# A change to a kernel

A Trainium2 kernel in raw Bass. Each change is traced through the code before it is run; then its result is given, and at the end why.

## The inputs

From the reference program:

~~~python
kernel_name = 'mk_adj_preln_d1_adj_r2_351932'
_drawn_inputs = setup_inputs
def setup_inputs(seed: int=0):
    np.random.seed(seed)
    _w = jnp.asarray
    def _rec_inputs():
        import jax
        import jax.numpy as jnp
        _gk = jax.random.key(seed)
        x = 0.0001732 + 1 * jax.random.normal(jax.random.fold_in(_gk, 1), (5120, 64), jnp.float32)
        _w = (1.0 + jnp.arange(5120, dtype=jnp.float32)) ** (-0.5)
        _w = _w / _w.mean()
        _pij = jnp.clip(0.00078125 * _w[:, None] * _w[None, :], 0.0, 1.0)
        _a = jax.random.uniform(jax.random.fold_in(_gk, 2), (5120, 5120)) < _pij
        _af = _a.astype(jnp.float32)
        _af = _af * jax.random.uniform(jax.random.fold_in(_gk, 3), (5120, 5120), jnp.float32, 0.05, 0.02)
        adj = _af
        return (x, adj)
    x, adj = _rec_inputs()
    def _L0_gnn_setup():
        import jax, jax.numpy as jnp
        import numpy as np
        N_USERS = 2048
        N_ITEMS = 3072
        EMB = 64
        LN_EPS = 1e-05
        key = jax.random.key(seed)
        ks = jax.random.split(key, 10)
        N = N_USERS + N_ITEMS
        ego = jax.random.normal(ks[0], (N, EMB), jnp.float32)
        adj = (jax.random.uniform(ks[1], (N, N), jnp.float32) < 0.01).astype(jnp.float32) * 0.02
        xav = float(np.sqrt(6.0 / (EMB + EMB)))
        W_u = jax.random.uniform(ks[2], (EMB, EMB), jnp.float32, -xav, xav)
        W_i = jax.random.uniform(ks[3], (EMB, EMB), jnp.float32, -xav, xav)
        diag_u = jax.random.uniform(ks[4], (N_USERS,), jnp.float32, 0.99, 1.01)
        diag_i = jax.random.uniform(ks[5], (N_ITEMS,), jnp.float32, 0.99, 1.01)
        par_u = jax.random.uniform(ks[6], (2,), jnp.float32, 0.0, 0.99)
        par_i = jax.random.uniform(ks[7], (2,), jnp.float32, 0.0, 0.99)
        ln_gamma = jnp.ones((EMB,), jnp.float32)
        ln_beta = jnp.zeros((EMB,), jnp.float32)
        return {'ego_embeddings': ego, 'adj': adj, 'W_u': W_u, 'diag_u': diag_u, 'par_u': par_u, 'W_i': W_i, 'diag_i': diag_i, 'par_i': par_i, 'ln_gamma': ln_gamma, 'ln_beta': ln_beta}
    _L0_gnn_all = _L0_gnn_setup()
    _L0_gnn_in = {k: v for k, v in _L0_gnn_all.items() if k in ('W_u', 'diag_u', 'par_u', 'W_i', 'diag_i', 'par_i', 'ln_gamma', 'ln_beta')}
    del _L0_gnn_all
    return {'x': x, 'adj': adj, 'L0_gnn_W_u': _L0_gnn_in['W_u'], 'L0_gnn_diag_u': _L0_gnn_in['diag_u'], 'L0_gnn_par_u': _L0_gnn_in['par_u'], 'L0_gnn_W_i': _L0_gnn_in['W_i'], 'L0_gnn_diag_i': _L0_gnn_in['diag_i'], 'L0_gnn_par_i': _L0_gnn_in['par_i'], 'L0_gnn_ln_gamma': _L0_gnn_in['ln_gamma'], 'L0_gnn_ln_beta': _L0_gnn_in['ln_beta']}
def setup_inputs(seed=0):
    import zlib
    import numpy as np
    out = dict(_drawn_inputs(seed))
    spreads = {'L0_gnn_ln_gamma': (1.0, 0.2), 'L0_gnn_ln_beta': (0.0, 0.1)}
    factors = {'L0_gnn_diag_u': 8.0, 'L0_gnn_W_i': 2.924, 'L0_gnn_diag_i': 8.0}
    for name, (base, spread) in spreads.items():
        noise = np.random.default_rng([zlib.crc32(name.encode()), seed]).standard_normal(out[name].shape)
        drawn = base * np.exp(spread * noise) if base else spread * noise
        out[name] = jnp.asarray(drawn.astype(out[name].dtype))
    for name, factor in factors.items():
        out[name] = (out[name] * factor).astype(out[name].dtype)
    return out
~~~

## The kernel

This version passes the check below. Parts that the changes do not touch are left out, as marked.

~~~python
import itertools
from contextlib import ExitStack
import concourse.bass as bass
from concourse import mybir
P = 128
N = 5120
D = 64
N_USERS = 2048
Q = 32
QUADRANTS = P // Q
ROWS = 1024
GROUPS = N // ROWS
GT = ROWS // P
HALF = GT // 2
WIDE = 256
PANELS = N // WIDE
LAST = PANELS - 1
BLOCKS = WIDE // P
STRIPS = WIDE // Q
TURNED = GROUPS - 1
LOADED = GROUPS - 1
TILES = N // P
USER_GROUPS = N_USERS // ROWS
BANK = 512
WEIGHTS = TILES + 4
GAMMA = WEIGHTS + 2 * P
SMALL = GAMMA + 2 * D + 1
UNITS = ((0, 4), (4, 8), (8, 16), (16, 24), (24, 32), (32, 40))
LATER = len(UNITS)
PAIRED = 4
QUADS = 4
EARLY = 2
WARM = 4
LN_EPS = 1e-5
F32 = mybir.dt.float32
ALU = mybir.AluOpType
ACT = mybir.ActivationFunctionType
AX = mybir.AxisListType
def gnn_layer(nc, x, small, adj_rows, adj_cols, adj_last, out):
    ctx = ExitStack()
    with ctx:
        def sb(name, shape):
            return ctx.enter_context(nc.sbuf_tensor(name, shape, F32))
        def ps(name, shape):
            return ctx.enter_context(nc.psum_tensor(name, shape, F32))
        def sem(name):
            return ctx.enter_context(nc.semaphore(name))
        natural = sb("natural", [P, 2, GROUPS, GT, WIDE])
# ... lines 49 to 54 left out
        smalls = sb("smalls", [P, SMALL])
# ... lines 56 to 60 left out
        wdiag = smalls[:, WEIGHTS:GAMMA].rearrange("p (n c) -> p n c", n=2)
        eps = sb("eps", [P, 1])
        idle = sb("idle", [P, 1])
        centred = sb("centred", [P, HALF, GT, D])
        squares = sb("squares", [P, 2, GT, D])
        scaled = sb("scaled", [P, 2, GT, D])
        h_in = strips[:, 1].rearrange("p c m t i -> p (c m t i)")[:, 0:TILES * D].rearrange("p (t d) -> p t d", d=D)
        total = sb("total", [P, 2, GT])
        var = sb("var", [P, 2, GT])
        rstd = sb("rstd", [P, 2, GT])
        rstd_diag = sb("rstd_diag", [P, 2, GT])
        across = sb("across", [P, 2, BANK])
        last_cols = natural[:, 0].rearrange("p m t c -> p m (t c)").rearrange("p m (s b c) -> p m s b c", s=2, b=BLOCKS)
        h_across = natural[:, 1, 0].rearrange("p t c -> p (t c)").rearrange("p (m k q i) -> p m k q i", m=TURNED,
                                                                            k=HALF, q=QUADRANTS)
        t_total = sb("t_total", [Q, STRIPS])
        t_high = sb("t_high", [D, WIDE])
        t_sum = sb("t_sum", [D, WIDE])
        t = centred.rearrange("p a (b u) d -> p a b u d", b=BLOCKS)
        h_acc = ps("h_acc", [P, GROUPS, BANK])
        t_acc = ps("t_acc", [P, 2, BANK])
        s_x = [sem(f"s_x{u}") for u in range(LATER)]
        s_small = sem("s_small")
        s_norm = sem("s_norm")
        s_natural = [[sem(f"s_natural{a}{m}") for m in range(GROUPS)] for a in range(2)]
# ... lines 86 to 91 left out
        s_ones = sem("s_ones")
# ... lines 93 to 107 left out
        s_res = sem("s_res")
        s_first = sem("s_first")
        s_strips = sem("s_strips")
        s_t_high = sem("s_t_high")
        s_t_sum = sem("s_t_sum")
        s_t_turned = sem("s_t_turned")
        s_t_total = sem("s_t_total")
        s_t_part = sem("s_t_part")
        s_t = sem("s_t")
        s_loaded_done = sem("s_loaded_done")
        s_strips_done = sem("s_strips_done")
# ... lines 119 to 131 left out
        s_o_done = sem("s_o_done")
        s_out = sem("s_out")
        def pairs(eng, pair):
            with eng.Fori(1, QUADS) as i:
                for c in range(2):
                    pair(4 * i + 2 * c, 2 * i + c, c)
            pair(LAST - 3, LAST // 2 - 1, 0)
        def firsts(g, m):
            return GROUPS * g + m + 1
        def firsts_pair(half, m):
            return 2 * (GROUPS * half + m + 1)
        def t_place(c, a):
            return c, slice(WIDE * a, WIDE * (a + 1))
        def t_single(g, a):
            return 1 - a if g >= LAST - 1 else a, slice(0, WIDE)
        def firsts_0(g, m):
            if g == 0:
                return (2, 4, 5, 6, 7)[m]
            return (1, 3, 8, 9, 10)[m]
        def part_bank(m):
            return (t_acc[:, 0], t_acc[:, 1], h_acc[:, 0], h_acc[:, 1])[m]
# ... lines 153 to 167 left out
        def rows_of(m):
            return slice(GT * m, GT * (m + 1))
# ... lines 170 to 177 left out
        def centred_of(u):
            lo, hi = UNITS[u]
            at = lo // GT % HALF
            return centred[:, at, lo % GT:lo % GT + hi - lo]
        def by_tile(v):
            return v.unsqueeze(2).to_broadcast([P, v.shape[1], D])
        block = ctx.enter_context(nc.Block())
        @block.sync
        def _(sp):
            def load_x(u):
                sp.dma_start(xs[:, unit(u), :], x[:, unit(u), :]).then_inc(s_x[u], 16)
            def load_natural(g, m):
                sp.dma_start(natural[:, g % 2, m].rearrange("p t c -> p (t c)"),
                             adj_rows[g, m]).then_inc(s_natural[g % 2][m], 16)
            def load_cols(g):
                sp.dma_start(cols[:, g % 2].rearrange("p s b c -> p (s b c)"),
                             adj_cols[g]).then_inc(s_cols[g % 2], 16)
# ... lines 195 to 202 left out
            for g in range(2):
                for m in (2, 3, 4):
                    load_natural(g, m)
            sp.dma_start(smalls[:, GAMMA:SMALL], small[:, GAMMA:SMALL]).then_inc(s_norm, 16)
            load_cols(0)
            def refill(g, m):
                if g < 4:
                    sp.wait_ge(s_first, firsts_0(g - 2, m))
                elif g < PAIRED + 2:
                    sp.wait_ge(s_first, firsts(g - 2, m))
                else:
                    sp.wait_ge(s_first, firsts_pair(g // 2 - 1, m))
                if m < TURNED:
                    sp.wait_ge(s_strips, TURNED * (g - 2) + m + 1)
                load_natural(g, m)
            def refill_cols(g):
                sp.wait_ge(s_loaded_done, g - 1)
                load_cols(g)
            for g in range(2, PAIRED + 2):
# ... lines 222 to 224 left out
                    load_cols(1)
                if g < PAIRED:
                    refill_cols(g)
            for g in range(PAIRED + 2, PANELS, 2):
                if g == PAIRED + 2:
                    for m in range(EARLY):
                        for a in range(2):
                            refill(g + a, m)
                    for a in range(2):
                        refill_cols(g - 2 + a)
                else:
                    for m in range(EARLY):
                        refill(g, m)
                    refill_cols(g - 2)
                    if g < LAST - 1:
                        for m in range(EARLY):
                            refill(g + 1, m)
                    refill_cols(g - 1)
                if g < LAST - 1:
                    for ms in ((2, 3), (4,)):
                        for a in range(2):
                            for m in ms:
                                refill(g + a, m)
                else:
                    for m in range(EARLY, GROUPS):
                        refill(g, m)
                    for m in range(GROUPS):
                        refill(g + 1, m)
            refill_cols(LAST - 1)
            for m in range(TURNED):
                sp.wait_ge(s_first, firsts(LAST - 1, m))
                sp.wait_ge(s_strips, TURNED * (LAST - 1) + m + 1)
                sp.dma_start(natural[:, 0, m].rearrange("p t c -> p (t c)"),
                             adj_last[m]).then_inc(s_natural[0][m], 16)
            sp.wait_ge(s_loaded_done, LAST - 1)
            load_cols(LAST)
            for m in range(TURNED):
                sp.wait_ge(s_o_added, m + 1)
                sp.dma_start(out[:, rows_of(m), :], xs[:, rows_of(m), :]).then_inc(s_out, 16)
            for part in range(2):
# ... lines 265 to 268 left out
        def _(pool):
# ... lines 270 to 280 left out
            for m in range(GROUPS):
                pool.wait_ge(s_e, LATER)
                nc.gpsimd.tensor_tensor(xs[:, rows_of(m), :], xs[:, rows_of(m), :], h_in[:, rows_of(m), :],
                                        ALU.add).then_inc(s_res_part, 1)
            pool.wait_ge(s_norm, 16)
            pool.wait_ge(s_t_part, 2)
            for m in range(GROUPS):
                pool.wait_ge(s_res_part, m + 1)
                nc.gpsimd.tensor_tensor(xs[:, rows_of(m), :], xs[:, rows_of(m), :],
                                        beta_s.unsqueeze(1).to_broadcast([P, GT, D]),
                                        ALU.add).then_inc(s_res, 1)
            pool.wait_ge(s_ones_zero, 1)
            pool.wait_ge(s_res, GROUPS)
            for d in range(2):
                nc.gpsimd.memset(ones[D * d:D * (d + 1), d:d + 1], 1.0).then_inc(s_ones, 1)
            pool.wait_ge(s_ones, 2)
            for m in range(LOADED):
                pool.wait_ge(s_o_scaled, m + 1)
                if m < LOADED - 1:
                    nc.gpsimd.tensor_tensor(scaled[:, m % 2], scaled[:, m % 2],
# ... lines 301 to 306 left out
        def _(act):
# ... lines 308 to 311 left out
            def square(u):
                act.wait_ge(s_centred, u + 1)
                if u >= 2:
                    act.wait_ge(s_var, u - 1)
                nc.scalar.activation(of(squares, u), centred_of(u), ACT.Square).then_inc(s_squares, 1)
# ... lines 317 to 320 left out
            def positive(u):
                act.wait_ge(s_turned, u + 1)
                if u >= 2:
                    act.wait_ge(s_dhw, u - 1)
                lo, hi = UNITS[u]
                nc.scalar.activation(across[:, u % 2, 0:(hi - lo) * D], unit_bank(u),
                                     ACT.Relu).then_inc(s_positive, 1)
            def layer_input(u):
                act.wait_ge(s_rstd, u + 1)
                for n, k in enumerate(range(*UNITS[u])):
                    last = nc.scalar.activation(h_in[:, k], centred_of(u)[:, n], ACT.Relu,
                                                scale=rstd[:, u % 2, n:n + 1])
                last.then_inc(s_h, 1)
            def keep_t_high(g, place, done):
                bank, columns = place
                act.wait_ge(s_first, done)
                if not (isinstance(g, int) and g == 0):
                    act.wait_ge(s_t_sum, g)
                nc.scalar.copy(t_high[:], t_acc[D:2 * D, bank, columns]).then_inc(s_t_high, 1)
            def spread_t(g, a):
                act.wait_ge(s_t_part, g + 1)
                for q in range(1, QUADRANTS):
                    part = t[Q * q:Q * (q + 1), a]
                    nc.scalar.copy(part[:, :, 0:QUADRANTS - q], t[0:Q, a, :, q:QUADRANTS])
                    last = nc.scalar.copy(part[:, :, QUADRANTS - q:QUADRANTS], t[0:Q, a, :, 0:q])
                last.then_inc(s_t, 1)
            def step(g, a, half):
                keep_t_high(g, t_single(g, a), firsts(g, GROUPS - 1))
                spread_t(g, a)
            def pair(g, half, c):
                for a in range(2):
                    keep_t_high(g + a, t_place(c, a), firsts_pair(half, GROUPS - 1))
                    spread_t(g + a, a)
            square(0)
            positive(0)
            square(1)
# ... lines 357 to 379 left out
                spread_t(g, g)
            for g in range(2, PAIRED):
                step(g, g % 2, g // 2)
            pairs(act, pair)
            for a in range(2):
                step(LAST - 1 + a, a, LAST // 2)
            def square_out(m):
                n = LATER + m
                act.wait_ge(s_o_turned, m + 1)
                act.wait_ge(s_var, n - 1)
                nc.scalar.activation(squares[:, n % 2], out_bank(m).rearrange("p (k d) -> p k d", d=D),
                                     ACT.Square).then_inc(s_squares, 1)
                std(n)
            act.wait_ge(s_strips_last, 1)
            for half in range(2):
                nc.scalar.copy(*strips_across(half, 0)).then_inc(s_o_low, 1)
# ... lines 396 to 406 left out
        def _(dve):
            def row_sums(u):
                dve.wait_ge(s_x[u], 16)
                nc.vector.tensor_reduce(of(total, u), xs[:, unit(u), :], AX.X, ALU.add).then_inc(s_total, 1)
# ... lines 411 to 420 left out
            def inverse_deviation(n, tiles=GT):
                dve.wait_ge(s_std, n + 1)
                if 2 <= n < LATER:
                    dve.wait_ge(s_h, n - 1)
                nc.vector.reciprocal(rstd[:, n % 2, 0:tiles], var[:, n % 2, 0:tiles]).then_inc(s_rstd, 1)
                dve.wait_ge(s_rstd, n + 1)
                return by_tile(rstd[:, n % 2, 0:tiles])
# ... lines 428 to 442 left out
            def turn_strips(g, a, half, m):
                dve.wait_ge(s_natural[a][m], 16 * (half + 1))
                if isinstance(g, int) and g == 1 and m == 0:
                    dve.wait_ge(s_res_part, GROUPS)
                if not (isinstance(g, int) and g < 2):
                    dve.wait_ge(s_strips_done, g - 1)
                nc.vector.transpose(strips[:, a, :, m].rearrange("p c t i -> p t c i"),
                                    natural[:, a, m].rearrange("p t (c j) -> p t c j", j=Q)).then_inc(s_strips, 1)
            def keep_t(g, a, place):
                dve.wait_ge(s_t_high, g + 1)
                if not (isinstance(g, int) and g == 0):
                    dve.wait_ge(s_t_part, g)
                bank, columns = place
                nc.vector.tensor_tensor(t_sum[:], t_acc[0:D, bank, columns], t_high[:], ALU.add).then_inc(s_t_sum, 1)
                dve.wait_ge(s_t_sum, g + 1)
                if not (isinstance(g, int) and g < PAIRED):
                    dve.wait_ge(s_loaded_done, g - 1)
                for d in range(D // Q):
                    last = nc.vector.transpose(t[0:Q, a, :, :, Q * d:Q * (d + 1)],
                                               t_sum[Q * d:Q * (d + 1), :].rearrange("p (b u j) -> p b u j", b=BLOCKS,
                                                                                     j=Q))
                last.then_inc(s_t_turned, 1)
                rows = t[0:Q, a].rearrange("p b u d -> p (b u) d")
                dve.wait_ge(s_t_turned, g + 1)
                nc.vector.tensor_reduce(t_total[:], rows, AX.X, ALU.add).then_inc(s_t_total, 1)
                dve.wait_ge(s_t_total, g + 1)
                nc.vector.scalar_tensor_tensor(rows, t_total[:].unsqueeze(2).to_broadcast([Q, STRIPS, D]), -1.0 / D,
                                               rows, ALU.mult, ALU.add).then_inc(s_t_part, 1)
            def step(g, a, half):
                for m in range(TURNED):
                    turn_strips(g, a, half, m)
                keep_t(g, a, t_single(g, a))
            def pair(g, half, c):
                for a in range(2):
                    for m in range(TURNED):
                        turn_strips(g + a, a, half, m)
                for a in range(2):
                    keep_t(g + a, a, t_place(c, a))
            def deviation(u):
                inverse_deviation(u, UNITS[u][1] - UNITS[u][0])
            row_sums(0)
# ... lines 484 to 531 left out
            keep_t(1, 1, t_single(1, 1))
            for g in range(2, PAIRED):
                step(g, g % 2, g // 2)
            pairs(dve, pair)
            for m in range(TURNED):
                turn_strips(LAST - 1, 0, LAST // 2, m)
            keep_t(LAST - 1, 0, t_single(LAST - 1, 0))
            keep_t(LAST, 1, t_single(LAST, 1))
            dve.wait_ge(s_strips_last, 1)
            for half in range(2):
                nc.vector.tensor_copy(*strips_across(half, 2)).then_inc(s_o_high, 1)
            dve.wait_ge(s_norm, 16)
            gamma_rows = gamma_s.unsqueeze(1).to_broadcast([P, GT, D])
# ... lines 545 to 592 left out
        def _(pe):
# ... lines 594 to 619 left out
            def first(g, a, half, m, ks=range(HALF)):
                if ks[0] == 0:
                    pe.wait_ge(s_natural[a][m], 16 * (half + 1))
                if m == 0 and g >= 2:
                    pe.wait_ge(s_t_sum, g - 2 if g == LAST - 1 else g - 1)
                bank, columns = t_single(g, a)
                for k in ks:
                    for s in range(2):
                        last = nc.tensor.matmul(t_acc[D * s:D * (s + 1), bank, columns], e[:, GT * m + 2 * k + s, :],
                                                natural[:, a, m, HALF * s + k],
                                                start=(m == 0 and k == 0),
                                                stop=(m == GROUPS - 1 and k == HALF - 1))
                if ks[-1] == HALF - 1:
                    last.then_inc(s_first, 1)
            def second_loaded(g, a, half, blocks=range(BLOCKS)):
                if blocks[0] == 0:
                    pe.wait_ge(s_cols[a], 16 * (half + 1))
                    pe.wait_ge(s_t, g + 1)
                for b in blocks:
                    for s in range(2):
                        last = nc.tensor.matmul(h_acc[D * s:D * (s + 1), LOADED], t[:, a, b, 0, :], cols[:, a, s, b],
                                                start=(isinstance(g, int) and g == 0 and b == 0),
                                                stop=(isinstance(g, int) and g == LAST and b == BLOCKS - 1),
                                                skip_group_check=True)
                if blocks[-1] == BLOCKS - 1:
                    last.then_inc(s_loaded_done, 1)
            def second_strips(g, a):
                pe.wait_ge(s_strips, TURNED * (g + 1))
                pe.wait_ge(s_t, g + 1)
                for b, u in itertools.product(range(BLOCKS), range(QUADRANTS)):
                    for q in range(QUADRANTS):
                        part = slice(Q * q, Q * (q + 1))
                        c = QUADRANTS * b + (q + u) % QUADRANTS
                        for s in range(2):
                            rows = strips[part, a, c, :, HALF * s:HALF * (s + 1)].rearrange("p m k i -> p m (k i)")
                            last = nc.tensor.matmul(h_acc[D * s:D * (s + 1), q],
                                                    t[part, a, b, u, :], rows,
                                                    start=(isinstance(g, int) and g == 0 and b == 0 and u == 0),
                                                    stop=(isinstance(g, int) and g == LAST and b == BLOCKS - 1
                                                          and u == QUADRANTS - 1),
                                                    skip_group_check=True)
                return last
            def step(g, a, half):
                for m in range(GROUPS):
                    first(g, a, half, m)
                second_loaded(g - 1, 1 - a, half - 1 + a)
                second_strips(g - 1, 1 - a).then_inc(s_strips_done, 1)
            def first_pair(half, c, ms):
                for m in ms:
                    for a in range(2):
                        pe.wait_ge(s_natural[a][m], 16 * (half + 1))
                    if m == 0:
                        if isinstance(half, int):
                            pe.wait_ge(s_t_sum, PAIRED - 1)
                        else:
                            pe.wait_ge(s_t_sum, 2 * half - 2)
                    for k in range(HALF):
                        for s, v in itertools.product(range(2), range(D // Q)):
                            lane = D * s + Q * v
                            last = nc.tensor.matmul(t_acc[lane:lane + Q, c].rearrange("p (a w) -> p a w", a=2),
                                                    e[:, GT * m + 2 * k + s, Q * v:Q * (v + 1)],
                                                    natural[:, :, m, HALF * s + k],
                                                    start=(m == 0 and k == 0),
                                                    stop=(m == GROUPS - 1 and k == HALF - 1))
                    last.then_inc(s_first, 2)
            def second_loaded_quarters(g, a, half):
                pe.wait_ge(s_cols[a], 16 * (half + 1))
                pe.wait_ge(s_t, g + 1)
                for b in range(BLOCKS):
                    for s, v in itertools.product(range(2), range(D // Q)):
                        lane = D * s + Q * v
                        last = nc.tensor.matmul(h_acc[lane:lane + Q, LOADED], t[:, a, b, 0, Q * v:Q * (v + 1)],
                                                cols[:, a, s, b], start=False, stop=False, skip_group_check=True)
                last.then_inc(s_loaded_done, 1)
            def second_pair(g, half):
                for a in range(2):
                    second_strips(g + a, a).then_inc(s_strips_done, 1)
                for a in range(2):
                    second_loaded_quarters(g + a, a, half)
            def last_columns(m, blocks):
                if blocks[0] == 0:
                    last_columns_ready(m)
# ... lines 702 to 764 left out
            for m in (2, 3, 4):
                first(1, 1, 0, m)
            second_strips(0, 0).then_inc(s_strips_done, 1)
            second_loaded(0, 0, 0)
            for g in range(2, PAIRED):
                step(g, g % 2, g // 2)
            second_strips(PAIRED - 1, 1).then_inc(s_strips_done, 1)
            second_loaded(PAIRED - 1, 1, PAIRED // 2 - 1)
            first_pair(PAIRED // 2, 0, range(GROUPS))
            with pe.Fori(1, QUADS) as i:
                for c in range(2):
                    first_pair(2 * i + c + 1, 1 - c, range(EARLY))
                    second_pair(4 * i + 2 * c, 2 * i + c)
                    first_pair(2 * i + c + 1, 1 - c, range(EARLY, GROUPS))
            for m in range(2 * EARLY):
                first(LAST - 1, 0, LAST // 2, m)
            second_pair(LAST - 3, LAST // 2 - 1)
            for m in range(2 * EARLY, GROUPS):
                first(LAST - 1, 0, LAST // 2, m)
            for m in range(GROUPS):
                first(LAST, 1, LAST // 2, m)
            second_strips(LAST - 1, 0).then_inc(s_strips_last, 1)
            last_columns(0, range(BLOCKS))
            for m in range(1, TURNED):
# ... lines 789 to 799 left out
def kernel(x, adj, L0_gnn_W_u, L0_gnn_diag_u, L0_gnn_par_u, L0_gnn_W_i, L0_gnn_diag_i, L0_gnn_par_i,
# ... lines 801 to 819 left out
    small[:, GAMMA + 2 * D] = np.tile(np.asarray(L0_gnn_ln_gamma), 2)
    last = np.asarray(adj)[:ROWS * TURNED, WIDE * LAST:].reshape(TURNED, 2, BANK, BLOCKS, P)
# ... lines 822 to 825 left out
        "adj_cols": np.ascontiguousarray(by_cols.transpose(2, 4, 0, 3, 1)).reshape(PANELS, P, 2 * BLOCKS * BANK),
        "adj_last": np.ascontiguousarray(last.transpose(0, 4, 1, 3, 2)).reshape(TURNED, P, 2 * BLOCKS * BANK),
    }
    nc = bacc.Bacc("TRN2", target_bir_lowering=False, num_devices=1)
    ins = [nc.dram_tensor(name, a.shape, F32, kind="ExternalInput").ap() for name, a in arrays.items()]
    out = nc.dram_tensor("out", (P, TILES, D), F32, kind="ExternalOutput").ap()
    gnn_layer(nc, *ins, out)
# ... lines 833 to 836 left out
~~~

## The check

Each version is built for the chip and then run in the instruction-level simulator with its race detector on. The run must end, and the outputs must be finite and agree with the reference within bounds. A version can fail by a data race, a semaphore race, a deadlock, NaN or inf, wrong values, a read of memory that it has not written, or a refusal by the build. The simulator fills memory that was never written with NaN and refuses most reads of bytes that still belong to an earlier tile.

## Change 1, to the kernel above

~~~diff
--- before.py
+++ after.py
@@ -28,9 +28,21 @@
 UNITS = ((0, 4), (4, 8), (8, 16), (16, 24), (24, 32), (32, 40))
 LATER = len(UNITS)
 PAIRED = 4
-QUADS = 4
+FIRST_HALF = PAIRED // 2
+LAST_HALF = LAST // 2 - 1
+ORDER = (0, 1, 4, 2, 3)
 EARLY = 2
+TURNS = (0, 1, 3, 2)
+SUMMED = (4, 3)
+FORMS = 4
+SUMS = 4 * len(SUMMED)
+LEFT = 4
+LANES = (((1, 0), (1, 1), (1, 2), (1, 3), (2, 0), (2, 1), (2, 2)),
+         ((5, 0), (5, 1), (5, 2), (5, 3), (3, 0), (6, 2), (6, 3)),
+         ((6, 0), (6, 1), (4, 0), (4, 1), (4, 2), (4, 3), (2, 3)),
+         ((7, 0), (7, 1), (7, 2), (7, 3), (3, 1), (3, 2), (3, 3)))
 WARM = 4
+SCRATCH = 256
 LN_EPS = 1e-5
 F32 = mybir.dt.float32
 ALU = mybir.AluOpType
@@ -61,24 +73,32 @@
         wdiag = smalls[:, WEIGHTS:GAMMA].rearrange("p (n c) -> p n c", n=2)
         eps = sb("eps", [P, 1])
         idle = sb("idle", [P, 1])
-        centred = sb("centred", [P, HALF, GT, D])
-        squares = sb("squares", [P, 2, GT, D])
-        scaled = sb("scaled", [P, 2, GT, D])
+        sums = sb("sums", [P, 2 * FORMS - 1, HALF, WIDE])
+        forms = sb("forms", [P, FORMS, len(SUMMED) * HALF, Q])
+        tokens = sb("tokens", [P, 2, GT, D])
+        def in_sums(n):
+            return sums[:, n].rearrange("p k c -> p (k c)")
+        squares = in_sums(0).rearrange("p (a t d) -> p a t d", a=2, d=D)
+        scaled = in_sums(1).rearrange("p (a t d) -> p a t d", a=2, d=D)
+        across = in_sums(2).rearrange("p (a c) -> p a c", a=2)
+        centred_late = in_sums(3).rearrange("p (a t d) -> p a t d", a=2, d=D)
         h_in = strips[:, 1].rearrange("p c m t i -> p (c m t i)")[:, 0:TILES * D].rearrange("p (t d) -> p t d", d=D)
         total = sb("total", [P, 2, GT])
         var = sb("var", [P, 2, GT])
         rstd = sb("rstd", [P, 2, GT])
         rstd_diag = sb("rstd_diag", [P, 2, GT])
-        across = sb("across", [P, 2, BANK])
         last_cols = natural[:, 0].rearrange("p m t c -> p m (t c)").rearrange("p m (s b c) -> p m s b c", s=2, b=BLOCKS)
         h_across = natural[:, 1, 0].rearrange("p t c -> p (t c)").rearrange("p (m k q i) -> p m k q i", m=TURNED,
                                                                             k=HALF, q=QUADRANTS)
         t_total = sb("t_total", [Q, STRIPS])
-        t_high = sb("t_high", [D, WIDE])
-        t_sum = sb("t_sum", [D, WIDE])
-        t = centred.rearrange("p a (b u) d -> p a b u d", b=BLOCKS)
+        t_high = sb("t_high", [D, 2 * WIDE])
+        t_sum = sb("t_sum", [D, 2 * WIDE])
+        seventh = sb("seventh", [Q, WIDE])
+        sixth = smalls[0:Q, WEIGHTS:GAMMA]
+        t = tokens.rearrange("p a (b u) d -> p a b u d", b=BLOCKS)
         h_acc = ps("h_acc", [P, GROUPS, BANK])
         t_acc = ps("t_acc", [P, 2, BANK])
+        x_acc = ps("x_acc", [P, BANK])
         s_x = [sem(f"s_x{u}") for u in range(LATER)]
         s_small = sem("s_small")
         s_norm = sem("s_norm")
@@ -108,6 +128,15 @@
         s_res = sem("s_res")
         s_first = sem("s_first")
         s_strips = sem("s_strips")
+        s_forms = sem("s_forms")
+        s_sums = sem("s_sums")
+        s_sixth = sem("s_sixth")
+        s_seventh = sem("s_seventh")
+        s_sixth_rest = sem("s_sixth_rest")
+        s_u = sem("s_u")
+        s_v = sem("s_v")
+        s_uv_high = sem("s_uv_high")
+        s_t_left = sem("s_t_left")
         s_t_high = sem("s_t_high")
         s_t_sum = sem("s_t_sum")
         s_t_turned = sem("s_t_turned")
@@ -132,16 +161,26 @@
         s_o_done = sem("s_o_done")
         s_out = sem("s_out")
         def pairs(eng, pair):
-            with eng.Fori(1, QUADS) as i:
-                for c in range(2):
-                    pair(4 * i + 2 * c, 2 * i + c, c)
-            pair(LAST - 3, LAST // 2 - 1, 0)
+            with eng.Fori(FIRST_HALF + 1, LAST_HALF + 1) as half:
+                pair(half)
         def firsts(g, m):
             return GROUPS * g + m + 1
         def firsts_pair(half, m):
-            return 2 * (GROUPS * half + m + 1)
-        def t_place(c, a):
-            return c, slice(WIDE * a, WIDE * (a + 1))
+            return 2 * (GROUPS * half + ORDER.index(m) + 1)
+        def sums_done(half, m, n=4):
+            return SUMS * (half - FIRST_HALF - 1) + 4 * SUMMED.index(m) + n
+        def turned_count(g, m):
+            return TURNED * g + (TURNS.index(m) if PAIRED <= g < LAST - 1 else m) + 1
+        def block_of(a, m, s):
+            return natural[:, a, m, HALF * s:HALF * (s + 1)]
+        def sum_of(m, n):
+            if m == TURNED:
+                return block_of(1, m, 0) if n == 2 else sums[:, (0, 1, None, 2)[n]]
+            return sums[:, FORMS - 1 + n]
+        def form_of(m, n):
+            return forms[:, n, HALF * SUMMED.index(m):HALF * (SUMMED.index(m) + 1)]
+        def t_place(a):
+            return 0, slice(WIDE * a, WIDE * (a + 1))
         def t_single(g, a):
             return 1 - a if g >= LAST - 1 else a, slice(0, WIDE)
         def firsts_0(g, m):
@@ -178,7 +217,8 @@
         def centred_of(u):
             lo, hi = UNITS[u]
             at = lo // GT % HALF
-            return centred[:, at, lo % GT:lo % GT + hi - lo]
+            of_two = tokens if at < 2 else centred_late
+            return of_two[:, at % 2, lo % GT:lo % GT + hi - lo]
         def by_tile(v):
             return v.unsqueeze(2).to_broadcast([P, v.shape[1], D])
         block = ctx.enter_context(nc.Block())
@@ -213,7 +253,7 @@
                 else:
                     sp.wait_ge(s_first, firsts_pair(g // 2 - 1, m))
                 if m < TURNED:
-                    sp.wait_ge(s_strips, TURNED * (g - 2) + m + 1)
+                    sp.wait_ge(s_strips, turned_count(g - 2, m))
                 load_natural(g, m)
             def refill_cols(g):
                 sp.wait_ge(s_loaded_done, g - 1)
@@ -225,31 +265,22 @@
                     load_cols(1)
                 if g < PAIRED:
                     refill_cols(g)
-            for g in range(PAIRED + 2, PANELS, 2):
-                if g == PAIRED + 2:
+            for g in range(PAIRED + 2, LAST - 1, 2):
+                for a in range(2):
                     for m in range(EARLY):
-                        for a in range(2):
-                            refill(g + a, m)
+                        refill(g + a, m)
+                for m in (4, 3, 2):
                     for a in range(2):
-                        refill_cols(g - 2 + a)
-                else:
-                    for m in range(EARLY):
-                        refill(g, m)
-                    refill_cols(g - 2)
-                    if g < LAST - 1:
-                        for m in range(EARLY):
-                            refill(g + 1, m)
-                    refill_cols(g - 1)
-                if g < LAST - 1:
-                    for ms in ((2, 3), (4,)):
-                        for a in range(2):
-                            for m in ms:
-                                refill(g + a, m)
-                else:
-                    for m in range(EARLY, GROUPS):
-                        refill(g, m)
-                    for m in range(GROUPS):
-                        refill(g + 1, m)
+                        refill(g + a, m)
+                for a in range(2):
+                    refill_cols(g - 2 + a)
+            for m in TURNS:
+                refill(LAST - 1, m)
+            for a in range(2):
+                refill_cols(LAST - 3 + a)
+            refill(LAST - 1, TURNED)
+            for m in range(GROUPS):
+                refill(LAST, m)
             refill_cols(LAST - 1)
             for m in range(TURNED):
                 sp.wait_ge(s_first, firsts(LAST - 1, m))
@@ -289,6 +320,32 @@
                 nc.gpsimd.tensor_tensor(xs[:, rows_of(m), :], xs[:, rows_of(m), :],
                                         beta_s.unsqueeze(1).to_broadcast([P, GT, D]),
                                         ALU.add).then_inc(s_res, 1)
+            parts = e[:, GT * 3:GT * 5].rearrange("p (m k s) (v d) -> p m k s v d", m=2, s=2, v=2)
+            for m in SUMMED:
+                low, high = (parts[:, m - 3, :, s] for s in range(2))
+                nc.gpsimd.tensor_tensor(form_of(m, 0), low[:, :, 1], low[:, :, 0], ALU.subtract).then_inc(s_forms, 1)
+                nc.gpsimd.tensor_tensor(form_of(m, 2), high[:, :, 1], low[:, :, 1], ALU.subtract).then_inc(s_forms, 1)
+                pool.wait_ge(s_forms, 4 * SUMMED.index(m) + 2)
+                nc.gpsimd.tensor_tensor(form_of(m, 1), high[:, :, 1], form_of(m, 0), ALU.subtract).then_inc(s_forms, 1)
+                pool.wait_ge(s_forms, 4 * SUMMED.index(m) + 3)
+                nc.gpsimd.tensor_tensor(form_of(m, 3), high[:, :, 0], form_of(m, 1), ALU.subtract).then_inc(s_forms, 1)
+            def add_blocks(half):
+                for m in SUMMED:
+                    for a in range(2):
+                        pool.wait_ge(s_natural[a][m], 16 * (half + 1))
+                    pool.wait_ge(s_first, firsts_pair(half - 1, m))
+                    nc.gpsimd.tensor_tensor(sum_of(m, 0), block_of(1, m, 0), block_of(1, m, 1),
+                                            ALU.add).then_inc(s_sums, 1)
+                    pool.wait_ge(s_sums, sums_done(half, m, 1))
+                    nc.gpsimd.tensor_tensor(sum_of(m, 2), block_of(0, m, 0), block_of(1, m, 0),
+                                            ALU.subtract).then_inc(s_sums, 1)
+                    nc.gpsimd.tensor_tensor(sum_of(m, 1), sum_of(m, 0), block_of(0, m, 0),
+                                            ALU.subtract).then_inc(s_sums, 1)
+                    pool.wait_ge(s_sums, sums_done(half, m, 3))
+                    nc.gpsimd.tensor_tensor(sum_of(m, 3), block_of(0, m, 1), sum_of(m, 1),
+                                            ALU.subtract).then_inc(s_sums, 1)
+            pairs(pool, add_blocks)
+            pool.wait_ge(s_sums, SUMS * (LAST_HALF - FIRST_HALF))
             pool.wait_ge(s_ones_zero, 1)
             pool.wait_ge(s_res, GROUPS)
             for d in range(2):
@@ -334,9 +391,11 @@
             def keep_t_high(g, place, done):
                 bank, columns = place
                 act.wait_ge(s_first, done)
-                if not (isinstance(g, int) and g == 0):
+                if g > 0:
                     act.wait_ge(s_t_sum, g)
-                nc.scalar.copy(t_high[:], t_acc[D:2 * D, bank, columns]).then_inc(s_t_high, 1)
+                if g == LAST - 1:
+                    act.wait_ge(s_t_left, LEFT * (LAST_HALF - FIRST_HALF + 1))
+                nc.scalar.copy(t_high[:, 0:WIDE], t_acc[D:2 * D, bank, columns]).then_inc(s_t_high, 1)
             def spread_t(g, a):
                 act.wait_ge(s_t_part, g + 1)
                 for q in range(1, QUADRANTS):
@@ -347,10 +406,18 @@
             def step(g, a, half):
                 keep_t_high(g, t_single(g, a), firsts(g, GROUPS - 1))
                 spread_t(g, a)
-            def pair(g, half, c):
+            def pair(half):
+                act.wait_ge(s_first, firsts_pair(half, ORDER[-1]))
+                act.wait_ge(s_t_left, LEFT * (half - FIRST_HALF))
+                nc.scalar.copy(t_high[:], t_acc[D:2 * D, 0]).then_inc(s_t_high, 2)
+                nc.scalar.copy(sixth, x_acc[2 * Q:3 * Q, 0:WIDE]).then_inc(s_sixth, 1)
+                nc.scalar.copy(seventh[:], x_acc[3 * Q:4 * Q, 0:WIDE]).then_inc(s_seventh, 1)
+                act.wait_ge(s_u, 2 * (half - FIRST_HALF) - 1)
+                nc.scalar.copy(sixth, x_acc[Q:2 * Q, WIDE:2 * WIDE]).then_inc(s_sixth_rest, 1)
+                act.wait_ge(s_v, half - FIRST_HALF)
+                nc.scalar.copy(t_high[Q:2 * Q, :], t_high[0:Q, :]).then_inc(s_uv_high, 1)
                 for a in range(2):
-                    keep_t_high(g + a, t_place(c, a), firsts_pair(half, GROUPS - 1))
-                    spread_t(g + a, a)
+                    spread_t(2 * half + a, a)
             square(0)
             positive(0)
             square(1)
@@ -380,6 +447,9 @@
                 spread_t(g, g)
             for g in range(2, PAIRED):
                 step(g, g % 2, g // 2)
+            for a in range(2):
+                keep_t_high(PAIRED + a, t_place(a), firsts_pair(FIRST_HALF, ORDER[-1]))
+                spread_t(PAIRED + a, a)
             pairs(act, pair)
             for a in range(2):
                 step(LAST - 1 + a, a, LAST // 2)
@@ -450,17 +520,20 @@
                                     natural[:, a, m].rearrange("p t (c j) -> p t c j", j=Q)).then_inc(s_strips, 1)
             def keep_t(g, a, place):
                 dve.wait_ge(s_t_high, g + 1)
-                if not (isinstance(g, int) and g == 0):
+                if g > 0:
                     dve.wait_ge(s_t_part, g)
                 bank, columns = place
-                nc.vector.tensor_tensor(t_sum[:], t_acc[0:D, bank, columns], t_high[:], ALU.add).then_inc(s_t_sum, 1)
+                nc.vector.tensor_tensor(t_sum[:, 0:WIDE], t_acc[0:D, bank, columns], t_high[:, 0:WIDE],
+                                        ALU.add).then_inc(s_t_sum, 1)
                 dve.wait_ge(s_t_sum, g + 1)
+                turn_t(g, a, slice(0, WIDE))
+            def turn_t(g, a, columns):
                 if not (isinstance(g, int) and g < PAIRED):
                     dve.wait_ge(s_loaded_done, g - 1)
                 for d in range(D // Q):
                     last = nc.vector.transpose(t[0:Q, a, :, :, Q * d:Q * (d + 1)],
-                                               t_sum[Q * d:Q * (d + 1), :].rearrange("p (b u j) -> p b u j", b=BLOCKS,
-                                                                                     j=Q))
+                                               t_sum[Q * d:Q * (d + 1), columns].rearrange("p (b u j) -> p b u j",
+                                                                                           b=BLOCKS, j=Q))
                 last.then_inc(s_t_turned, 1)
                 rows = t[0:Q, a].rearrange("p b u d -> p (b u) d")
                 dve.wait_ge(s_t_turned, g + 1)
@@ -468,16 +541,51 @@
                 dve.wait_ge(s_t_total, g + 1)
                 nc.vector.scalar_tensor_tensor(rows, t_total[:].unsqueeze(2).to_broadcast([Q, STRIPS, D]), -1.0 / D,
                                                rows, ALU.mult, ALU.add).then_inc(s_t_part, 1)
+            def keep_t_pair(half):
+                first, second = t_sum[0:Q, 0:WIDE], t_sum[0:Q, WIDE:2 * WIDE]
+                upper = t_sum[Q:2 * Q, :]
+                u, v = t_high[0:Q, 0:WIDE], t_high[0:Q, WIDE:2 * WIDE]
+                left = LEFT * (half - FIRST_HALF)
+                dve.wait_ge(s_t_high, 2 * half + 2)
+                dve.wait_ge(s_t_part, 2 * half)
+                nc.vector.tensor_tensor(t_sum[:], t_acc[0:D, 0], t_high[:], ALU.add).then_inc(s_t_sum, 2)
+                dve.wait_ge(s_t_sum, 2 * half + 2)
+                dve.wait_ge(s_sixth, half - FIRST_HALF)
+                nc.vector.tensor_tensor(u, x_acc[0:Q, 0:WIDE], sixth, ALU.add).then_inc(s_u, 1)
+                nc.vector.tensor_tensor(first, x_acc[0:Q, 0:WIDE], first, ALU.add).then_inc(s_t_left, 1)
+                dve.wait_ge(s_u, 2 * (half - FIRST_HALF) - 1)
+                dve.wait_ge(s_sixth_rest, half - FIRST_HALF)
+                nc.vector.tensor_tensor(u, u, sixth, ALU.add).then_inc(s_u, 1)
+                dve.wait_ge(s_u, 2 * (half - FIRST_HALF))
+                dve.wait_ge(s_seventh, half - FIRST_HALF)
+                nc.vector.tensor_tensor(v, u, seventh[:], ALU.add).then_inc(s_v, 1)
+                dve.wait_ge(s_v, half - FIRST_HALF)
+                nc.vector.tensor_tensor(second, second, v, ALU.add).then_inc(s_t_left, 1)
+                fifth = x_acc[Q:2 * Q, 0:WIDE].unsqueeze(1).to_broadcast([Q, 2, WIDE])
+                both = upper.rearrange("p (a w) -> p a w", a=2)
+                nc.vector.tensor_tensor(both, fifth, both, ALU.add).then_inc(s_t_left, 1)
+                dve.wait_ge(s_t_left, left + 3)
+                dve.wait_ge(s_uv_high, half - FIRST_HALF)
+                nc.vector.tensor_tensor(upper, upper, t_high[Q:2 * Q, :], ALU.add).then_inc(s_t_left, 1)
+                dve.wait_ge(s_t_left, left + 4)
+                for a in range(2):
+                    turn_t(2 * half + a, a, slice(WIDE * a, WIDE * (a + 1)))
             def step(g, a, half):
                 for m in range(TURNED):
                     turn_strips(g, a, half, m)
                 keep_t(g, a, t_single(g, a))
-            def pair(g, half, c):
+            def turn_pair(half, t_ready):
+                for m in TURNS:
+                    turn_strips(2 * half, 0, half, m)
+                for m in TURNS[:-1]:
+                    turn_strips(2 * half + 1, 1, half, m)
+                t_ready(half)
+                turn_strips(2 * half + 1, 1, half, TURNS[-1])
+            def keep_t_plain(half):
                 for a in range(2):
-                    for m in range(TURNED):
-                        turn_strips(g + a, a, half, m)
-                for a in range(2):
-                    keep_t(g + a, a, t_place(c, a))
+                    keep_t(2 * half + a, a, t_place(a))
+                    dve.wait_ge(s_t_part, 2 * half + a + 1)
+                    nc.vector.memset(t_total[:], 0.0).then_inc(s_t_left, LEFT // 2)
             def deviation(u):
                 inverse_deviation(u, UNITS[u][1] - UNITS[u][0])
             row_sums(0)
@@ -532,7 +640,8 @@
             keep_t(1, 1, t_single(1, 1))
             for g in range(2, PAIRED):
                 step(g, g % 2, g // 2)
-            pairs(dve, pair)
+            turn_pair(FIRST_HALF, keep_t_plain)
+            pairs(dve, lambda half: turn_pair(half, keep_t_pair))
             for m in range(TURNED):
                 turn_strips(LAST - 1, 0, LAST // 2, m)
             keep_t(LAST - 1, 0, t_single(LAST - 1, 0))
@@ -664,38 +773,71 @@
                     first(g, a, half, m)
                 second_loaded(g - 1, 1 - a, half - 1 + a)
                 second_strips(g - 1, 1 - a).then_inc(s_strips_done, 1)
-            def first_pair(half, c, ms):
-                for m in ms:
-                    for a in range(2):
-                        pe.wait_ge(s_natural[a][m], 16 * (half + 1))
-                    if m == 0:
-                        if isinstance(half, int):
-                            pe.wait_ge(s_t_sum, PAIRED - 1)
-                        else:
-                            pe.wait_ge(s_t_sum, 2 * half - 2)
-                    for k in range(HALF):
-                        for s, v in itertools.product(range(2), range(D // Q)):
-                            lane = D * s + Q * v
-                            last = nc.tensor.matmul(t_acc[lane:lane + Q, c].rearrange("p (a w) -> p a w", a=2),
-                                                    e[:, GT * m + 2 * k + s, Q * v:Q * (v + 1)],
-                                                    natural[:, :, m, HALF * s + k],
-                                                    start=(m == 0 and k == 0),
-                                                    stop=(m == GROUPS - 1 and k == HALF - 1))
-                    last.then_inc(s_first, 2)
-            def second_loaded_quarters(g, a, half):
+            def ready(half, m):
+                for a in range(2):
+                    pe.wait_ge(s_natural[a][m], 16 * (half + 1))
+            def first_plain(half, m):
+                ready(half, m)
+                if m == ORDER[0]:
+                    pe.wait_ge(s_t_sum, 2 * half)
+                for k in range(HALF):
+                    for s, v in itertools.product(range(2), range(D // Q)):
+                        lane = slice(D * s + Q * v, D * s + Q * (v + 1))
+                        last = nc.tensor.matmul(t_acc[lane, 0].rearrange("p (a w) -> p a w", a=2),
+                                                e[:, GT * m + 2 * k + s, Q * v:Q * (v + 1)],
+                                                natural[:, :, m, HALF * s + k],
+                                                start=(m == ORDER[0] and k == 0), stop=False, skip_group_check=True)
+                last.then_inc(s_first, 2)
+            def product(m, n, k):
+                def tile(s, v):
+                    return e[:, GT * m + 2 * k + s, Q * v:Q * (v + 1)]
+                if n == 1:
+                    return tile(0, 0), block_of(0, m, 0)[:, k]
+                if n == 2:
+                    return tile(1, 0), block_of(0, m, 1)[:, k]
+                if n == 3:
+                    return tile(1, 1), sum_of(m, 3)[:, k]
+                if n == 4:
+                    return form_of(m, 3)[:, k], block_of(1, m, 1)[:, k]
+                return form_of(m, n - 5)[:, k], sum_of(m, n - 5)[:, k]
+            def place_of(lane, n):
+                part = slice(Q * lane, Q * (lane + 1))
+                if n in (2, 3, 4):
+                    return t_acc[part, 0, WIDE * (n == 4):WIDE * (1 + (n == 4))]
+                rest = n == 6 and lane == 1
+                return x_acc[part, WIDE * rest:WIDE * (1 + rest)]
+            def first_summed(half, m):
+                ready(half, m)
+                pe.wait_ge(s_sums, sums_done(half, m))
+                for i in range(len(LANES[0])):
+                    for lane in range(QUADRANTS):
+                        n, k = LANES[lane][i]
+                        weights_in, columns_in = product(m, n, k)
+                        last = nc.tensor.matmul(place_of(lane, n), weights_in, columns_in,
+                                                start=(m == SUMMED[0] and i == 0), stop=False, skip_group_check=True)
+                last.then_inc(s_first, 2)
+            def first_rest(half):
+                first_summed(half, 4)
+                first_plain(half, 2)
+                first_summed(half, 3)
+            def first_early(half):
+                for m in range(EARLY):
+                    first_plain(half, m)
+            def loaded_quarters(g, a, half):
                 pe.wait_ge(s_cols[a], 16 * (half + 1))
                 pe.wait_ge(s_t, g + 1)
                 for b in range(BLOCKS):
                     for s, v in itertools.product(range(2), range(D // Q)):
-                        lane = D * s + Q * v
-                        last = nc.tensor.matmul(h_acc[lane:lane + Q, LOADED], t[:, a, b, 0, Q * v:Q * (v + 1)],
+                        lane = slice(D * s + Q * v, D * s + Q * (v + 1))
+                        last = nc.tensor.matmul(h_acc[lane, LOADED], t[:, a, b, 0, Q * v:Q * (v + 1)],
                                                 cols[:, a, s, b], start=False, stop=False, skip_group_check=True)
                 last.then_inc(s_loaded_done, 1)
-            def second_pair(g, half):
+            def strips_pair(half):
                 for a in range(2):
-                    second_strips(g + a, a).then_inc(s_strips_done, 1)
+                    second_strips(2 * half + a, a).then_inc(s_strips_done, 1)
+            def loaded_pair(half):
                 for a in range(2):
-                    second_loaded_quarters(g + a, a, half)
+                    loaded_quarters(2 * half + a, a, half)
             def last_columns(m, blocks):
                 if blocks[0] == 0:
                     last_columns_ready(m)
@@ -769,18 +911,25 @@
             for g in range(2, PAIRED):
                 step(g, g % 2, g // 2)
             second_strips(PAIRED - 1, 1).then_inc(s_strips_done, 1)
+            for m in ORDER:
+                first_plain(FIRST_HALF, m)
             second_loaded(PAIRED - 1, 1, PAIRED // 2 - 1)
-            first_pair(PAIRED // 2, 0, range(GROUPS))
-            with pe.Fori(1, QUADS) as i:
-                for c in range(2):
-                    first_pair(2 * i + c + 1, 1 - c, range(EARLY))
-                    second_pair(4 * i + 2 * c, 2 * i + c)
-                    first_pair(2 * i + c + 1, 1 - c, range(EARLY, GROUPS))
+            first_early(FIRST_HALF + 1)
+            pe.wait_ge(s_forms, 4 * len(SUMMED))
+            with pe.Fori(FIRST_HALF, LAST_HALF - 1) as half:
+                strips_pair(half)
+                first_rest(half + 1)
+                loaded_pair(half)
+                first_early(half + 2)
+            strips_pair(LAST_HALF - 1)
+            first_rest(LAST_HALF)
+            loaded_pair(LAST_HALF - 1)
             for m in range(2 * EARLY):
                 first(LAST - 1, 0, LAST // 2, m)
-            second_pair(LAST - 3, LAST // 2 - 1)
+            strips_pair(LAST_HALF)
             for m in range(2 * EARLY, GROUPS):
                 first(LAST - 1, 0, LAST // 2, m)
+            loaded_pair(LAST_HALF)
             for m in range(GROUPS):
                 first(LAST, 1, LAST // 2, m)
             second_strips(LAST - 1, 0).then_inc(s_strips_last, 1)
@@ -826,7 +975,7 @@
         "adj_cols": np.ascontiguousarray(by_cols.transpose(2, 4, 0, 3, 1)).reshape(PANELS, P, 2 * BLOCKS * BANK),
         "adj_last": np.ascontiguousarray(last.transpose(0, 4, 1, 3, 2)).reshape(TURNED, P, 2 * BLOCKS * BANK),
     }
-    nc = bacc.Bacc("TRN2", target_bir_lowering=False, num_devices=1)
+    nc = bacc.Bacc("TRN2", target_bir_lowering=False, num_devices=1, dynamic_dma_scratch_size=SCRATCH)
     ins = [nc.dram_tensor(name, a.shape, F32, kind="ExternalInput").ap() for name, a in arrays.items()]
     out = nc.dram_tensor("out", (P, TILES, D), F32, kind="ExternalOutput").ap()
     gnn_layer(nc, *ins, out)
~~~

### Trace

**Step 1. Hunks, in order.**
- Constants: `QUADS` goes. `FIRST_HALF` = 2, `LAST_HALF` = 8, `ORDER` = (0,1,4,2,3), `TURNS` = (0,1,3,2), `SUMMED` = (4,3), `SUMS` = 8, `LEFT` = 4, `LANES`, `SCRATCH`.
- SBUF: `centred`, `squares`, `scaled`, `across` go. `sums`, `forms`, `tokens`, `seventh` come, with views of `sums`; `t_high` and `t_sum` widen; `sixth` aliases `wdiag`.
- PSUM: `x_acc` is the eighth bank. Nine semaphores are added.
- Helpers: new counts `firsts_pair`, `sums_done`, `turned_count`; `centred_of` picks `tokens` or `centred_late`.
- SP: new refill order. Pool: forms and `add_blocks`. ACT: new `pair`. DVE: `turn_t`, `keep_t_pair`, `turn_pair`.
- PE: `first_plain`, `first_summed`, new loop. Build: smaller DMA scratch.

**Step 2. Does the seven-product algebra hold?** Write A11, A12, A21, A22 for `tile(s, v)` at (0,0), (1,0), (0,1), (1,1), and B11, B21, B12, B22 for `block_of(a, m, s)` at a=0 then a=1.
- Forms: F0=A21−A11, F2=A22−A21, F1=A22−F0, F3=A12−F1.
- Sums: S0=B12+B22, S2=B11−B12, S1=S0−B11, S3=B21−S1.
- `u` = P1+P6 = A11(B12+B22)+(A22−A21)(B12+B22−B11).
- `v` = u+F2·S2 = A11B12+A11B22+(A22−A21)B22.
- C11 = P1+P2. C12 = v+F3·B22 = A11B12+A12B22. C22 = v+P5 = A21B12+A22B22. C21 = u+P5+A22·S3 = A21B11+A22B21.

All four agree. `LANES` holds every (n,k) once: 7×4 = 28 entries. Products 2 and 4 fall in lanes 0 and 2 (output half 0), product 3 in lanes 1 and 3, so the `t_high` fold is right. Product 6 is split between lane 2 and lane 1's second half, and both parts are added into `u`.

**Step 3. PSUM bits.** At i=0 every lane writes `x_acc`, with `start=(m == SUMMED[0] and i == 0)`. The Trainium skill's PSUM page says such a start clears the bank on the written quadrants, so lane 1's columns 256:512 are overwritten at (6,2) and added to at (6,3). In `t_acc` bank 0 the start is m=0, k=0 over all 512 columns of each lane; later products add. `stop=False` throughout carries `skip_group_check=True`; that page says last_mm has no observable effect. What the builder does with an unstopped group when `first(LAST...)` starts in bank 0 is not shown.

**Step 4. Is `x_acc` overwritten while half h is still read?** The next writer is `first_rest(h+1)`, after `strips_pair(h)`, which waits `s_t` ≥ 2h+2. That needs `spread_t`, then `s_t_part`, which follows `dve.wait_ge(s_t_left, left + 4)`; all `x_acc` reads precede it. Bank 0 is guarded by `pe.wait_ge(s_t_sum, 2 * half)`: for half 3 that is 6, both sums of half 2. `first(19)` waits 18, after half 8.

**Step 5. Can ACT and DVE collide in `x_acc`?** ACT reads quadrants 2 and 3, then quadrant 1; DVE reads quadrant 0. DVE reads quadrant 1 (`fifth`) only after `s_v`, which followed `s_sixth_rest`. Different quadrants of a bank may be read together, by the PSUM page.

**Step 6. `sixth`, `t_high` and DVE operands.** At half 3: `s_t_high` reaches 8, `s_t_sum` 8, `s_sixth` 1, `s_u` 1; ACT overwrites `sixth` after `s_u` ≥ 1, DVE's second add waits `s_sixth_rest` 1, `s_u` 2, `s_v` 1; then ACT copies u and v to partitions 32–63. The final add has both SBUF inputs at partition 32. Each DVE add takes at most one PSUM input. At half 4 ACT waits `s_t_left` ≥ 8, so last use of `t_high` is over. At half 8 the total is 4+6·4 = 28, equal to `LEFT * (LAST_HALF - FIRST_HALF + 1)`.

**Step 7. Is the plain memset of `t_total` ordered with the next reduce?** Between memset for g=4 and reduce for g=5 stand waits on `s_t_sum` and `s_t_turned`, raised by later instructions of DVE's FIFO queue, so the memset is finished. For half 3 `s_t_left` itself is waited on.

**Step 8. Pool's in-place sum.** `sum_of(4, 2)` overwrites `block_of(1, 4, 0)`. S0 read it before (wait `sums_done(half, m, 1)`); no product uses B12 directly, and strips turn only m<4. PE waits `sums_done(half, m)`: 4 then 8 at half 3, 48 at half 8. Refills wait `s_first`, so they follow Pool's reads transitively. Reuse of `sums` waits `firsts_pair(half - 1, m)`. First use, half 3, follows half 2's first products, hence all of `e`, hence `squares`, `across` and `centred_late`. Forms come after `pool.wait_ge(s_e, LATER)`, and PE waits for 8. The last prologue reader of `wdiag` is in omitted `weights`; its placement is not guessed.

**Step 9. Counts and deadlock.** `s_first` is 20 after g=3; half 2 takes 22 to 30, half 8 ends at 90, and `firsts(18,0)` = 91. PE issues 0,1 early and 4,2,3 in `first_rest`, matching `ORDER`. `turned_count` follows `TURNS`; DVE's held-back m=2 is last in both.
- Cycle question at half h: SP's refill of (2h+1, 2) waits for the strip after `t_ready(h−1)`. That needs `loaded_pair(h−2)`, whose columns SP issued one trip earlier.
- `first_early(h+1)` needs `t_sum` 2h+2, from half h's first products, already issued by PE.
- Tail: `refill_cols(16)`, `(17)` wait 15 and 16, given by `loaded_pair(7)` before `first(18)`; `strips_pair(8)` comes before `first(18, 4)`, and neither waits on the other. No cycle.

**Step 10. Space.** PSUM is 5+2+1 = 8 banks, exactly 16 KiB. SBUF growth: +28672+4096+4096+1024+1024+1024−20480 = 19456 bytes. From visible uses: natural 81920, cols 16384, strips 65536, xs and e 20480, smalls 1716, sums 28672, forms 4096, tokens 4096, t_high and t_sum 4096, seventh 1024, small ones about 300: about 228320, against 229376 − 256 = 229120. Omitted allocations must fit in some 800 bytes. Lines 49–54 are left out, so this stays open; the cut scratch evidently makes the room. Whether Pool's omitted lines use that scratch is not shown.

**Step 11. Weighing.** No printed line yields a fault. The riskiest new access is PE restarting `x_acc` for half h+1, closed by `pe.wait_ge(s_t, g + 1)` in `second_strips`. What is left is a tight SBUF total and builder limits, a refusal if anything. The forecast is a pass.

Verdict before the run: it passes the check (chance of passing: 78 in 100).

### Result

The version passed the check.

## Why change 1 passed

A near version failed with a data race:

~~~text
RaceCondition: Serialization hazard (Pool instruction with Q7 core 4 writing SBUF partitions 64-79 then Pool instruction with Q7 core 0 writing SBUF partitions 64-79): the earlier instruction is Pool instruction #78 and engine Pool is only synchronized with Pool instructions through #77 when the current instruction issues; two Q7 cores both reading, or both writing, the same 16 SBUF partitions at the same time can corrupt data and hang the Pool engine (seen on trn2 hardware). Make the Pool engine wait for the earlier instruction's completion before it issues the current one.
Earlier instruction:
[cut]
~~~

From that version to this one:

~~~diff
--- before.py
+++ after.py
@@ -346,4 +346,5 @@
                                             ALU.subtract).then_inc(s_sums, 1)
             pairs(pool, add_blocks)
+            pool.wait_ge(s_sums, SUMS * (LAST_HALF - FIRST_HALF))
             pool.wait_ge(s_ones_zero, 1)
             pool.wait_ge(s_res, GROUPS)
~~~

The easiest place to break was on Pool, where `add_blocks` now stands just before the `ones` memsets. The last subtract writes `sum_of(3, 3)` on all 128 partitions from partition 0, so core 4 writes 64-79. The memset at d=1 starts at partition 64, so core 0 writes 64-79. The rule is the message's: two cores must not both write the same 16 partitions at once. The Trainium skill's GPSIMD page adds that consecutive Pool instructions are no barrier between cores.

Inside `add_blocks` the last wait is `sums_done(half, m, 3)`, which is 40 + 4 + 3 = 47 at half 8. The last subtract brings `s_sums` to 48 and is not covered. `pool.wait_ge(s_res, GROUPS)` covers only the earlier beta adds; before the change those were the last printed Pool writes there, so it was enough.

The near version differs only by lacking `pool.wait_ge(s_sums, SUMS * (LAST_HALF - FIRST_HALF))`, that is 8 × 6 = 48. Its message has Pool synchronized through #77 and blames #78, likely that last subtract, followed by the d=1 memset; the second instruction is not named. The added wait orders them.

On a chip. No chip run of this version is shown, and a pass in the simulator leaves that open.

The trace in hindsight. The forecast was right, but by checks that miss the case's main risk: step 8 counted `s_sums` to 48 for PE's wait and never set Pool's last subtract beside the `ones` memset at partition 64, nor quoted the wait between them. Step 1 lists `add_blocks` without that wait. The pass settles the SBUF total left open in step 10, the unstopped accumulation groups of step 3 as far as the builder and simulator go, and the deadlock question of step 9. Steps 8 and 10 leaned on left-out lines: the last `wdiag` reader, the unseen allocations and whether Pool uses the scratch.

To carry over. When Pool work is added in front of a Pool instruction that starts at another partition, check that a wait covers the completion of the very last added instruction, since the two number their cores from different starts.
